# A change to a kernel

A Trainium2 kernel in raw Bass. Each change is traced through the code before it is run; then its result is given, and at the end why.

## The inputs

From the reference program:

~~~python
kernel_name = 'mk_vit_tower_d2_tok_img2048_r4_ec91c6'
~~~

The reference program's inputs, by name, type and shape:

~~~text
x: float32 [8, 256, 64, 2]
L0_tok_log_dt: float32 [256]
L0_tok_log_w_real: float32 [256, 64]
L0_tok_w_imag: float32 [256, 64]
L0_attn_W: float32 [512, 1536]
L0_attn_b: float32 [1536]
L0_ffn_Wr: float32 [8, 512]
L0_ffn_Wg: float32 [8, 352, 512]
L0_ffn_Wu: float32 [8, 352, 512]
L0_ffn_Wd: float32 [8, 512, 352]
L0_ffn_Wsg: float32 [704, 512]
L0_ffn_Wsu: float32 [704, 512]
L0_ffn_Wsd: float32 [512, 704]
L1_attn_w_qkv: float32 [1536, 512]
L1_attn_b_qkv: float32 [1536]
L1_attn_w_out: float32 [512, 512]
L1_attn_b_out: float32 [512]
L1_ffn_w1: float32 [2048, 512]
L1_ffn_w2: float32 [512, 2048]
~~~

## The kernel

This version passes the check below. Parts that the changes do not touch are left out, as marked.

~~~python
from contextlib import ExitStack
import numpy as np
import concourse.bass as bass
from concourse import mybir
F32 = mybir.dt.float32
I32 = mybir.dt.int32
BF16 = mybir.dt.bfloat16
ALU = mybir.AluOpType
ACT = mybir.ActivationFunctionType
AX = mybir.AxisListType
P = 128
B, S, D = 8, 256, 512
T = B * S
QD = D // P
# ... lines 15 to 17 left out
E, FE, FS = 8, 352, 704
NCH = -(-(E * FE + FS) // P)
GRP = 7
NG = NCH // GRP
H, HD = 16, 32
FF = 2048
# ... lines 24 to 26 left out
class Steps:
    def __init__(self, eng, sem, start=0):
        self.eng, self.sem, self.n = eng, sem, start
    def link(self, ins):
        ins.then_inc(self.sem, 1)
        self.n += 1
        self.eng.wait_ge(self.sem, self.n)
def bc(ap, shape):
    return ap.to_broadcast(shape)
def s4_stage(nc, hT, prm, xri, cst):
# ... lines 37 to 40 left out
    with ExitStack() as ctx:
        def sb(name, shape, dt=F32):
            return ctx.enter_context(nc.sbuf_tensor(name, shape, dt))
        def sem(name):
            return ctx.enter_context(nc.semaphore(name))
# ... lines 46 to 65 left out
        ps = ctx.enter_context(nc.psum_tensor("s4_ps", [P, 2, GH // 2, B, QD, 2], F32))
# ... lines 67 to 82 left out
        def _(dve):
# ... lines 84 to 157 left out
            with dve.Fori(0, NIT // 2) as it:
# ... lines 159 to 169 left out
        def _(pool):
# ... lines 171 to 181 left out
            for Cx, second, op in ((C1, 0, ALU.subtract), (C2, 1, ALU.add)):
                st.link(g.tensor_tensor(Cx[:], C[:, 0], Db[second], ALU.mult))
                st.link(g.tensor_tensor(Cw[:], C[:, 1], Db[1 - second], ALU.mult))
# ... lines 185 to 187 left out
            with pool.Fori(0, NIT // 2) as it:
# ... lines 189 to 195 left out
        def _(act):
            a = nc.scalar
            act.wait_ge(s_dve, N_FR)
            a.activation(th[:], are[:], ACT.Tanh, scale=0.5).then_inc(s_small, 1)
            for n in range(3):
                for j in range(8):
                    ins = a.activation(tab[:, 2 * n + 1, :, j], are[:], ACT.Exp, scale=float(STEP[n] * j))
                ins.then_inc(s_dec, 1)
            a.activation(sh[:], fr[:], ACT.Sin, scale=TWO_PI / 2).then_inc(s_small, 1)
            a.activation(chf[:], fr[:], ACT.Sin, scale=TWO_PI / 2, bias=cs[:, 39:40]).then_inc(s_small, 1)
            for q in range(6):
                act.wait_ge(s_ph, q + 1)
                a.activation(kk[:, q % 2], kk[:, q % 2], ACT.Sin, scale=-TWO_PI, bias=cs[:, RAD + q:RAD + q + 1]).then_inc(s_wave, 1)
            with act.Fori(0, NIT // 2) as it:
                for w in range(2):
                    act.wait_ge(s_mm[w], it + 1)
                    hs = bass.ds(it * GH + w * (GH // 2), GH // 2)
                    for ch in range(2):
                        for odd in range(2):
                            dst = hT[64 * odd:64 * odd + 64].rearrange("p q (c h two) -> p two h c q", c=B, two=2)[:, ch, hs]
                            ins = a.activation(dst, ps[64 * ch:64 * ch + 64, w, :, :, :, odd], ACT.Copy)
                    ins.then_inc(s_ev[w], 1)
        @block.tensor
        def _(pe):
            with pe.Fori(0, NIT // 2) as it:
                for w in range(2):
# ... lines 222 to 224 left out
                    for h in range(GH):
                        half = 64 * (h % 2)
                        for n, Gx in enumerate((G1, G2)):
                            mm = nc.tensor.matmul(ps[half:half + 64, w, h // 2], Et[:, w, h, :], Gx[:, w, h],
                                                  start=(n == 0), stop=(n == 1), skip_group_check=True)
                    mm.then_inc(s_mm[w], 1)
# ... lines 231 to 246 left out
class LayerNorm:
    def __init__(self, name, nc, ctx, hT, xn, ones, eps, stat_ps):
        def sb(n, shape):
            return ctx.enter_context(nc.sbuf_tensor(f"{name}_{n}", shape, F32))
        def sem(n):
            return ctx.enter_context(nc.semaphore(f"{name}_{n}"))
# ... lines 253 to 256 left out
        self.s_pair, self.s_sum, self.s_mean, self.s_xc, self.s_sq, self.s_qpair, self.s_qsum, self.s_var, self.s_std, self.s_rs, self.s_xn = (
# ... lines 258 to 267 left out
    def pe_mean(self, pe, t):
        pe.wait_ge(self.s_sum, t + 1)
        pe.wait_ge(self.s_xc, t)
        self.nc.tensor.matmul(self.ps[:, 0], self.ones[:], self.sum[:], start=True, stop=True).then_inc(self.s_mean, 1)
    def dve_center(self, dve, t):
# ... lines 273 to 276 left out
        self.nc.vector.tensor_tensor(self.xc[:], self.h(t), mean, ALU.subtract).then_inc(self.s_xc, 1)
    def act_square(self, act, t):
        act.wait_ge(self.s_xc, t + 1)
# ... lines 280 to 303 left out
def attn_stage(nc, hT, xn, ones, eps, w_d, b_d):
    with ExitStack() as ctx:
        def sb(name, shape, dt=F32):
            return ctx.enter_context(nc.sbuf_tensor("at_" + name, shape, dt))
        def sem(name):
            return ctx.enter_context(nc.semaphore("at_" + name))
        W = sb("W", [P, QD, 3 * D])
# ... lines 311 to 319 left out
        ps = ctx.enter_context(nc.psum_tensor("at_ps", [P, 2, 3, TB], F32))
# ... lines 321 to 336 left out
        def _(pool):
            with pool.Fori(0, NTB) as t:
# ... lines 339 to 341 left out
        def _(pe):
# ... lines 343 to 345 left out
            def block_of(t, last):
                pe.wait_ge(ln.s_xn, t + 1)
                for fc in range(QD):
# ... lines 349 to 354 left out
                    for m in range(3):
                        for kc in range(QD):
                            mm = nc.tensor.matmul(ps[:, p, m], W[:, kc, m * D + fc * P:m * D + fc * P + P],
                                                  xn[:, bass.ds(t, 1), kc].squeeze(1), start=(kc == 0), stop=(kc == QD - 1))
                    mm.then_inc(s_mm[p], 1)
            with pe.Fori(0, LOOP) as t:
# ... lines 361 to 363 left out
        def _(act):
# ... lines 365 to 387 left out
            with act.Fori(0, LOOP) as t:
# ... lines 389 to 391 left out
        def _(dve):
# ... lines 393 to 420 left out
            with dve.Fori(0, LOOP) as t:
                block_of(t, False)
            block_of(LOOP, True)
def moe_stage(nc, hT, xn, ones, eps, wr_d, wx_d, sel_d, id_d, tri_d):
    with ExitStack() as ctx:
        def sb(name, shape, dt=F32):
            return ctx.enter_context(nc.sbuf_tensor("mo_" + name, shape, dt))
        def sem(name):
            return ctx.enter_context(nc.semaphore("mo_" + name))
        NT = T // P
        Wr = sb("Wr", [P, QD, E])
        ident = sb("ident", [P, P])
        tri = sb("tri", [P, E, E])
        gates = sb("gates", [E + 1, T])
        with ExitStack() as rc:
            def rb(name, shape):
                return rc.enter_context(nc.sbuf_tensor("ro_" + name, shape, F32))
            lt = rb("logitsT", [E, T])
            lg = rb("scores", [P, NT, E])
            red = rb("reduced", [P, NT])
            cmp = rb("compared", [P, NT, E, E])
            eq = rb("equal", [P, NT, E, E])
            rank = rb("rank", [P, NT, E])
            stat = rc.enter_context(nc.psum_tensor("ro_stat", [P, 2, TB], F32))
            rp = rc.enter_context(nc.psum_tensor("ro_ps", [P, 4, TB], F32))
            ln = LayerNorm("ln2", nc, rc, hT, xn, ones, eps, stat)
            s_ld = rc.enter_context(nc.semaphore("ro_loaded"))
            s_ones, s_lg, s_lc, s_lt, s_ex, s_rc, s_tr, s_gc = (rc.enter_context(nc.semaphore("ro_" + n)) for n in (
# ... lines 449 to 451 left out
            with nc.Block() as block:
                @block.sync
                def _(sp):
                    sp.dma_start(Wr[:], wr_d).then_inc(s_ld, 16)
                    sp.dma_start(ident[:], id_d).then_inc(s_ld, 16)
                    sp.dma_start(tri[:], tri_d).then_inc(s_ld, 16)
                @block.gpsimd
                def _(pool):
                    with pool.Fori(0, NTB) as t:
# ... lines 461 to 463 left out
                def _(pe):
                    with pe.Fori(0, NTB) as t:
# ... lines 466 to 468 left out
                    for t in range(NTB):
                        pe.wait_ge(ln.s_xn, t + 1)
                        for kc in range(QD):
                            mm = nc.tensor.matmul(rp[0:E, t], Wr[:, kc], xn[:, t, kc], start=(kc == 0), stop=(kc == QD - 1))
                        mm.then_inc(s_lg, 1)
                    pe.wait_ge(s_lc, NTB)
                    for n in range(NT):
                        mm = nc.tensor.transpose(rp[:, 0, n * E:n * E + E], lt[:, n * P:n * P + P], ident[0:E, 0:E])
                    mm.then_inc(s_lt, 1)
                    pe.wait_ge(s_w, 1)
                    for n in range(NT):
                        mm = nc.tensor.transpose(rp[0:E, n // 4, n % 4 * P:n % 4 * P + P], lg[:, n], ident[:])
                    mm.then_inc(s_tr, 1)
                @block.scalar
                def _(act):
                    with act.Fori(0, NTB) as t:
                        ln.act_square(act, t)
                        ln.act_std(act, t)
                    for t in range(NTB):
                        act.wait_ge(s_lg, t + 1)
                        nc.scalar.activation(lt[:, t * TB:t * TB + TB], rp[0:E, t], ACT.Copy).then_inc(s_lc, 1)
# ... lines 490 to 492 left out
                def _(dve):
# ... lines 494 to 496 left out
                    with dve.Fori(0, NTB) as t:
                        ln.dve_center(dve, t)
                        ln.dve_norm(dve, t)
                    per = [P, NT, E]
                    dve.wait_ge(s_lt, 1)
                    logits = rp[:, 0, 0:NT * E].rearrange("p (n e) -> p n e", e=E)
# ... lines 503 to 509 left out
                    one, two = lg[:].unsqueeze(3).to_broadcast([P, NT, E, E]), lg[:].unsqueeze(2).to_broadcast([P, NT, E, E])
# ... lines 511 to 513 left out
                    st.link(v.tensor_tensor(eq[:], eq[:], tri[:].unsqueeze(1).to_broadcast([P, NT, E, E]), ALU.mult))
# ... lines 515 to 520 left out
                    for t in range(NTB):
                        v.tensor_copy(gates[0:E, t * TB:t * TB + TB], rp[0:E, t]).then_inc(s_gc, 1)
# ... lines 523 to 526 left out
        ps = ctx.enter_context(nc.psum_tensor("mo_ps", [P, 3, TB], F32))
        acc = ctx.enter_context(nc.psum_tensor("mo_acc", [P, QD, TB], F32))
        s_w = [sem(f"weights_loaded{w}") for w in range(2)]
        s_free = [sem(f"weights_used{w}") for w in range(2)]
        s_g, s_u, s_si, s_sg, s_hd, s_dn, s_sum, s_add = (sem(n) for n in (
# ... lines 532 to 536 left out
        def _(sp):
            with sp.Fori(0, NG // 2) as g2:
# ... lines 539 to 544 left out
        def _(pe):
            with pe.Fori(0, NG // 2) as g2:
                for w in range(2):
                    with pe.Fori(0, NTB) as t:
# ... lines 549 to 551 left out
                        def down(c):
# ... lines 553 to 555 left out
                            for q in range(QD):
                                mm = nc.tensor.matmul(acc[:, q], wx[:, w, c, 2, q * P:q * P + P], hd[:, c % 2], start=(c == 0), stop=(c == GRP - 1))
                            mm.then_inc(s_dn, 1)
                        for c in range(GRP):
                            pe.wait_ge(s_si, k0 + c)
                            for kc in range(QD):
                                mm = nc.tensor.matmul(ps[:, 0], wx[:, w, c, 0, kc * P:kc * P + P], xn[:, bass.ds(t, 1), kc].squeeze(1), start=(kc == 0), stop=(kc == QD - 1))
                            mm.then_inc(s_g, 1)
# ... lines 564 to 570 left out
                        pe.wait_ge(s_dn, k0 + GRP)
# ... lines 572 to 574 left out
        def _(act):
            with act.Fori(0, NG // 2) as g2:
                for w in range(2):
                    with act.Fori(0, NTB) as t:
# ... lines 579 to 584 left out
        def _(dve):
            v = nc.vector
            with dve.Fori(0, NG // 2) as g2:
                for w in range(2):
                    with dve.Fori(0, NTB) as t:
                        n0 = before(g2, w, t)
                        k0 = n0 * GRP
                        for c in range(GRP):
                            dve.wait_ge(s_si, k0 + (c + 1))
                            dve.wait_ge(s_u, k0 + (c + 1))
                            dve.wait_ge(s_dn, k0 + max(c - 1, 0))
# ... lines 596 to 601 left out
def lightning_stage(nc, hT, xn, ones, eps, w_d, b_d, bv_d, wo_d, bo_d, mask_d, id_d):
    with ExitStack() as ctx:
        def sb(name, shape, dt=F32):
            return ctx.enter_context(nc.sbuf_tensor("li_" + name, shape, dt))
        def sem(name):
            return ctx.enter_context(nc.semaphore("li_" + name))
        SC = S + P
        TT = TB // P
        W = sb("W", [P, QD, 3 * D])
# ... lines 611 to 615 left out
        ident = sb("ident", [P, P])
        s_ld = sem("constants_loaded")
        with ExitStack() as lc:
            stat = lc.enter_context(nc.psum_tensor("li_stat", [P, 2, TB], F32))
            ln = LayerNorm("ln3", nc, lc, hT, xn, ones, eps, stat)
            with nc.Block() as block:
                @block.sync
                def _(sp):
                    for dst, src in ((W, w_d), (Wo, wo_d), (bqk, b_d), (bv, bv_d), (bo, bo_d), (mask, mask_d), (ident, id_d)):
                        sp.dma_start(dst[:], src).then_inc(s_ld, 16)
                @block.gpsimd
                def _(pool):
                    with pool.Fori(0, NTB) as t:
# ... lines 629 to 631 left out
                def _(pe):
                    with pe.Fori(0, NTB) as t:
# ... lines 634 to 636 left out
                def _(act):
                    with act.Fori(0, NTB) as t:
# ... lines 639 to 641 left out
                def _(dve):
                    with dve.Fori(0, NTB) as t:
# ... lines 644 to 652 left out
        sc = ctx.enter_context(nc.psum_tensor("li_sc", [P, 4, TB], F32))
        av = ctx.enter_context(nc.psum_tensor("li_av", [P, 2, TB], F32))
        s_xc, s_hc, s_ht, s_tok = sem("input_copied"), sem("block_added"), sem("block_turned"), sem("block_stored")
# ... lines 656 to 663 left out
        def _(act):
            a = nc.scalar
            with act.Fori(0, NTB) as t:
                act.wait_ge(s_pj[(2 * QD + TT - 1) % 2], t * (NU // 2))
                act.wait_ge(s_ld, 7 * 16)
                a.activation(xcur[:], xn[:, bass.ds(t, 1)].squeeze(1), ACT.Copy).then_inc(s_xc, 1)
# ... lines 670 to 675 left out
                for g in range(NGR):
# ... lines 677 to 680 left out
                    a.activation(at[:, fc, b * S:b * S + S], av[:, g % 2, 0:S], ACT.Copy).then_inc(s_at, 1)
        @block.vector
        def _(dve):
            v = nc.vector
            dve.wait_ge(s_ld, 7 * 16)
            with dve.Fori(0, NTB) as t:
# ... lines 687 to 705 left out
                dve.wait_ge(s_xc, t + 1)
# ... lines 707 to 712 left out
        def _(pe):
            pe.wait_ge(s_ld, 7 * 16)
            with pe.Fori(0, NTB) as t:
# ... lines 716 to 718 left out
                pe.wait_ge(s_xc, t + 1)
                for i in range(2 * QD):
                    m, fc = i % 2, i // 2
                    dst = bank(i)
                    for kc in range(QD):
                        mm = nc.tensor.matmul(dst, W[:, kc, m * D + fc * P:m * D + fc * P + P], xcur[:, kc], start=(kc == 0), stop=(kc == QD - 1))
                    mm.then_inc(s_pj[i % 2], 1)
                for i in range(TT):
                    u = 2 * QD + i
                    dst = bank(u)
                    for kc in range(QD):
                        mm = nc.tensor.matmul(dst, xcur[:, kc, i * P:i * P + P], W[:, kc, 2 * D:3 * D], start=(kc == 0), stop=(kc == QD - 1))
                    mm.then_inc(s_pj[u % 2], 1)
                pe.wait_ge(s_pe[0], t * (NU // 2) + (2 * QD + TT) // 2)
                pe.wait_ge(s_pe[1], t * (NU // 2) + (2 * QD + TT) // 2)
                def scores(g):
                    b, fc = g // QD, g % QD
                    pe.wait_ge(s_pt, t * NGR + g)
                    for j in range(4):
                        r = slice(HD * j, HD * j + HD)
                        nc.tensor.matmul(sc[:, j, 0:S], qk[r, 1, fc, b * S:b * S + P], qk[r, 0, fc, b * S:b * S + S], start=True, stop=True, skip_group_check=True)
                        mm = nc.tensor.matmul(sc[:, j, S:SC], qk[r, 1, fc, b * S + P:b * S + S], qk[r, 0, fc, b * S + P:b * S + S], start=True, stop=True, skip_group_check=True)
                    mm.then_inc(s_sc, 1)
                def sums(g):
# ... lines 743 to 745 left out
                    for j in range(4):
# ... lines 747 to 749 left out
                        mm = nc.tensor.matmul(av[r, g % 2, P:S], vt[:, 2 * b + 1, f], pt[:, g % 2, j, S:SC], start=False, stop=True, skip_group_check=True)
                    mm.then_inc(s_av, 1)
# ... lines 752 to 757 left out
                for i in range(QD):
                    u = 2 * QD + TT + i
                    dst = bank(u)
                    for kc in range(QD):
                        mm = nc.tensor.matmul(dst, Wo[:, kc, i * P:i * P + P], at[:, kc], start=(kc == 0), stop=(kc == QD - 1))
                    mm.then_inc(s_pj[u % 2], 1)
                pe.wait_ge(s_pe[0], t * (NU // 2) + (2 * QD + TT + QD) // 2)
                pe.wait_ge(s_pe[1], t * (NU // 2) + (2 * QD + TT + QD) // 2)
                for i in range(TT):
                    u = 2 * QD + TT + QD + i
                    dst = bank(u)
                    for q in range(QD):
                        mm = nc.tensor.transpose(dst[:, q * P:q * P + P], hcur[:, q, i * P:i * P + P], ident[:])
                    mm.then_inc(s_pj[u % 2], 1)
# ... lines 772 to 774 left out
def ffn_stage(nc, htok, ones, eps, w1_d, w2_d, id_d, out_d):
    with ExitStack() as ctx:
        def sb(name, shape, dt=F32):
            return ctx.enter_context(nc.sbuf_tensor("ff_" + name, shape, dt))
        def sem(name):
            return ctx.enter_context(nc.semaphore("ff_" + name))
        NT, FK = T // P, FF // P
        NP, PW = QD * FF // 2048, 2048
        w1 = sb("w1", [P, QD, FF], BF16)
        w2 = sb("w2", [P, FK, D], BF16)
        ident = sb("ident", [P, P], BF16)
        inv = sb("inv", [P, 2])
        stats = sb("stats", [P, NT, 6])
        mv = sb("mv", [P, NT, 2])
        rstd = sb("rstd", [P, NT])
        hid = htok[:].rearrange("p b q (n f) -> p (b q) (n f)", f=D)
        with ExitStack() as wc:
            raw = [wc.enter_context(nc.sbuf_tensor(f"ff_raw{m}", [P, NP, PW], F32)) for m in range(2)]
            wk = wc.enter_context(nc.sbuf_tensor("ff_wk", [P, 2, PW], F32))
            idf = wc.enter_context(nc.sbuf_tensor("ff_idf", [P, P], F32))
            ssq = wc.enter_context(nc.sbuf_tensor("ff_ssq", [P, 2, NP], F32))
            sums = wc.enter_context(nc.sbuf_tensor("ff_sums", [P, 2], F32))
            rms = wc.enter_context(nc.sbuf_tensor("ff_rms", [P, 2], F32))
            pm = wc.enter_context(nc.psum_tensor("ff_pm", [P, 2], F32))
            s_ld = [wc.enter_context(nc.semaphore(f"ff_raw_loaded{m}")) for m in range(2)]
            s_id, s_sq, s_sm, s_ms, s_mx, s_rt, s_ch, s_st, s_sd, s_wk = (wc.enter_context(nc.semaphore("ff_" + n)) for n in (
                "ident_loaded", "squares_summed", "sums_ready", "mean_ready", "mean_held", "roots_ready", "prep_chain", "stats_ready", "std_ready", "rounded"))
            with nc.Block() as block:
                @block.sync
                def _(sp):
                    sp.dma_start(idf[:], id_d).then_inc(s_id, 16)
                    for m, src in enumerate((w1_d, w2_d)):
                        for i in range(NP):
                            sp.dma_start(raw[m][:, i], src[:, i * PW:i * PW + PW]).then_inc(s_ld[m], 16)
                @block.scalar
                def _(act):
                    a = nc.scalar
                    for m in range(2):
                        for i in range(NP):
                            act.wait_ge(s_ld[m], 16 * NP)
                            a.activation(wk[:, i % 2], raw[m][:, i], ACT.Square, accum_out=ssq[:, m, i:i + 1]).then_inc(s_sq, 1)
                            act.wait_ge(s_sq, m * NP + i + 1)
                    act.wait_ge(s_st, 1)
                    a.activation(rstd[:], mv[:, :, 1], ACT.Sqrt, bias=eps[:, 0:1]).then_inc(s_sd, 1)
                    act.wait_ge(s_mx, 1)
                    a.activation(inv[:], sums[:], ACT.Sqrt).then_inc(s_rt, 1)
                @block.tensor
                def _(pe):
                    pe.wait_ge(s_sm, 1)
                    nc.tensor.matmul(pm[:], ones[:], sums[:], start=True, stop=True).then_inc(s_ms, 1)
                @block.vector
                def _(dve):
                    v = nc.vector
                    st = Steps(dve, s_ch)
                    for n in range(NT):
                        v.bn_stats(stats[:, n], hid[:, n]).then_inc(s_ch, 1)
                        st.n += 1
                    dve.wait_ge(s_ch, st.n)
                    for n in range(NT):
                        ins = v.bn_aggr(mv[:, n], stats[:, n])
                    ins.then_inc(s_st, 1)
                    dve.wait_ge(s_sd, 1)
                    st.link(v.reciprocal(rstd[:], rstd[:]))
                    dve.wait_ge(s_id, 16)
                    v.tensor_copy(ident[:], idf[:]).then_inc(s_ch, 1)
                    st.n += 1
                    dve.wait_ge(s_sq, 2 * NP)
                    v.tensor_reduce(sums[:], ssq[:], AX.X, ALU.add).then_inc(s_sm, 1)
                    dve.wait_ge(s_ms, 1)
                    v.tensor_scalar(sums[:], pm[:], 1.0 / FF, EPS, ALU.mult, ALU.max).then_inc(s_mx, 1)
                    dve.wait_ge(s_rt, 1)
                    st.link(v.reciprocal(rms[:], inv[:]))
                    st.link(v.tensor_scalar(inv[:], inv[:], 1.0 / 127.0, None, ALU.mult))
                    for m, dst in enumerate((w1[:].rearrange("p a b -> p (a b)"), w2[:].rearrange("p a b -> p (a b)"))):
                        for i in range(NP):
                            k = wk[:, i % 2]
                            st.link(v.tensor_scalar(k, raw[m][:, i], rms[:, m:m + 1], 1.0, ALU.mult, ALU.min))
                            st.link(v.tensor_scalar(k, k, -1.0, MAGIC, ALU.max, ALU.add))
                            st.link(v.tensor_scalar(dst[:, i * PW:i * PW + PW], k, MAGIC, None, ALU.subtract))
        xf = sb("xf", [P, 2, D])
        xq = sb("xq", [P, 2, D], BF16)
        xqT = sb("xqT", [P, 2, QD, P], BF16)
        gf = sb("gf", [P, 2, FF])
        gq = sb("gq", [P, 2, FF], BF16)
        gqT = sb("gqT", [P, 2, FK, P], BF16)
        mx = sb("mx", [P, 2, 2])
        qs = sb("qs", [P, 2, 2])
        os = sb("os", [P, 2, 2])
        ot = sb("ot", [P, 2, D])
        pa = ctx.enter_context(nc.psum_tensor("ff_pa", [P, 4, 512], F32))
        po = ctx.enter_context(nc.psum_tensor("ff_po", [P, 512], F32))
        px = ctx.enter_context(nc.psum_tensor("ff_px", [P, QD, P], BF16))
        pg = ctx.enter_context(nc.psum_tensor("ff_pg", [P, FK, P], BF16))
        s_c1, s_c2 = sem("input_chain"), sem("hidden_chain")
        s_os1, s_os2 = sem("input_scale_ready"), sem("hidden_scale_ready")
        s_xq, s_xt, s_xc, s_up, s_ge, s_gq, s_gt, s_gc, s_dn, s_o = (sem(n) for n in (
            "input_rounded", "input_turned", "input_copied", "up_ready", "gelu_ready", "hidden_rounded", "hidden_turned", "hidden_copied", "down_ready", "tile_done"))
        s_out = [sem(f"tile_stored{w}") for w in range(2)]
# ... lines 873 to 880 stand in the diff
                for w in range(2):
                    sp.wait_ge(s_o, i * 2 + (w + 1))
                    sp.dma_start(out_v[:, bass.ds(i * 2 + w, 1)].squeeze(1), ot[:, w]).then_inc(s_out[w], 16)
            for w in range(2):
                sp.wait_ge(s_out[w], 16 * NT // 2)
# ... lines 886 to 893 stand in the diff
                    c[0] += 1
                    dve.wait_ge(s_c1, n * N1 + c[0])
                x, m, q = xf[:, w], mx[:, w, 0:1], qs[:, w, 0:1]
                h = hid[:, bass.ds(n, 1)].squeeze(1)
                link(v.tensor_scalar(x, h, mv[:, bass.ds(n, 1), 0], rstd[:, bass.ds(n, 1)], ALU.subtract, ALU.mult))
                link(v.tensor_reduce(m, x, AX.X, ALU.max, apply_absolute_value=True))
                link(v.tensor_scalar(m, m, EPS, None, ALU.max))
                v.tensor_scalar(os[:, w, 0:1], m, inv[:, 0:1], None, ALU.mult).then_inc(s_os1, 1)
                link(v.reciprocal(q, m))
                link(v.tensor_scalar(q, q, 127.0, None, ALU.mult))
# ... lines 904 to 911 stand in the diff
                    c[0] += 1
                    dve.wait_ge(s_c2, n * N2 + c[0])
                dve.wait_ge(s_ge, n * 4 + 4)
                x, m, q = gf[:, w], mx[:, w, 1:2], qs[:, w, 1:2]
                link(v.tensor_reduce(m, x, AX.X, ALU.max, apply_absolute_value=True))
                link(v.tensor_scalar(m, m, EPS, None, ALU.max))
                v.tensor_scalar(os[:, w, 1:2], m, inv[:, 1:2], None, ALU.mult).then_inc(s_os2, 1)
                link(v.reciprocal(q, m))
                link(v.tensor_scalar(q, q, 127.0, None, ALU.mult))
# ... lines 921 to 975 stand in the diff
        s4_stage(nc, hT, s4_prm, s4_x, s4_cst)
        xn = ctx.enter_context(nc.sbuf_tensor("xn", [P, NTB, QD, TB], F32))
        ones = ctx.enter_context(nc.sbuf_tensor("ones", [P, P], F32))
        eps = ctx.enter_context(nc.sbuf_tensor("eps", [P, 1], F32))
        with nc.Block() as block:
            @block.vector
            def _(dve):
                nc.vector.memset(ones[:], 1.0 / D)
                nc.vector.memset(eps[:], EPS)
        if upto >= 2:
            attn_stage(nc, hT, xn, ones, eps, at_w, at_b)
        if upto >= 3:
            moe_stage(nc, hT, xn, ones, eps, ro_w, mo_w, mo_sel, ident, tri)
        if upto >= 4:
            lightning_stage(nc, hT, xn, ones, eps, li_w, li_b, li_bv, li_wo, li_bo, li_mask, ident)
        if upto >= 5:
            ffn_stage(nc, xn, ones, eps, ff_w1, ff_w2, ident, out)
        else:
            s_dump = ctx.enter_context(nc.semaphore("dump"))
            with nc.Block() as block:
                @block.sync
                def _(sp):
                    src = xn[:] if upto == 4 else hT[:]
                    sp.dma_start(out.rearrange("(p a) d -> p (a d)", p=P), src.rearrange("p a b c -> p (a b c)") if upto == 4 else src.rearrange("p a b -> p (a b)")).then_inc(s_dump, 16)
                    sp.wait_ge(s_dump, 16)
def constants():
    row = np.arange(NCH * P)
    expert = np.where(row < E * FE, row // FE, E)
    sel = (expert[None, :] == np.arange(E + 1)[:, None]).astype(np.float32)
    tri = np.tril(np.ones((E, E), np.float32), -1)
    start = 2.0 ** (-2.0 ** (-(np.log2(H) - 3)))
    lam = np.exp(-np.array([start ** (i + 1) for i in range(H)], np.float32)).astype(np.float64)
    gap = np.arange(S)[None, :] - np.arange(P)[:, None]
    full = np.where(gap >= 0, lam[:, None, None] ** np.maximum(gap, 0), 0.0)
    mask = np.concatenate([full, full[:, :, :P]], 2).transpose(1, 0, 2)
    return {
        "s4_cst": s4_constants(),
        "mo_sel": sel.reshape(E + 1, NG, GRP, P),
        "ident": np.eye(P, dtype=np.float32),
        "tri": np.broadcast_to(tri, (P, E, E)),
        "li_mask": mask.astype(np.float32),
    }
def laid_out(x, L0_tok_log_dt, L0_tok_log_w_real, L0_tok_w_imag, L0_attn_W, L0_attn_b, L0_ffn_Wr, L0_ffn_Wg, L0_ffn_Wu, L0_ffn_Wd,
             L0_ffn_Wsg, L0_ffn_Wsu, L0_ffn_Wsd, L1_attn_w_qkv, L1_attn_b_qkv, L1_attn_w_out, L1_attn_b_out, L1_ffn_w1, L1_ffn_w2):
    prm, xri = s4_inputs(x, L0_tok_log_dt, L0_tok_log_w_real, L0_tok_w_imag)
    def rows(w):
        return w.reshape(-1, P, w.shape[1]).transpose(1, 0, 2)
    def units(routed, shared):
        w = np.concatenate([routed.reshape(E * FE, D), shared], 0)
        return np.pad(w, ((0, NCH * P - len(w)), (0, 0)))
    up = [units(a, b).reshape(NCH, P, QD, P).transpose(0, 3, 2, 1).reshape(NCH, P, D) for a, b in ((L0_ffn_Wg, L0_ffn_Wsg), (L0_ffn_Wu, L0_ffn_Wsu))]
    down = units(L0_ffn_Wd.transpose(0, 2, 1), L0_ffn_Wsd.T).reshape(NCH, P, D)
    return {
        "s4_prm": prm, "s4_x": xri,
        "at_w": rows(L0_attn_W), "at_b": L0_attn_b.reshape(3, QD, P).transpose(2, 0, 1),
        "ro_w": rows(L0_ffn_Wr.T), "mo_w": np.stack([*up, down], 2),
        "li_w": rows(L1_attn_w_qkv.T), "li_b": L1_attn_b_qkv[:2 * D].reshape(2, QD, P).transpose(2, 0, 1),
        "li_bv": np.broadcast_to(L1_attn_b_qkv[2 * D:], (P, D)), "li_wo": rows(L1_attn_w_out.T), "li_bo": L1_attn_b_out.reshape(QD, P).T,
        "ff_w1": rows(L1_ffn_w1.T).reshape(P, -1), "ff_w2": rows(L1_ffn_w2.T).reshape(P, -1),
    }
def kernel(**inputs):
    import concourse.bacc as bacc
    from concourse.bass_utils import run_bass_kernel_spmd
    arrays = {k: np.ascontiguousarray(v) for k, v in (laid_out(**{k: np.asarray(v) for k, v in inputs.items()}) | constants()).items()}
    nc = bacc.Bacc("TRN2", target_bir_lowering=False, num_devices=1)
    aps = {k: nc.dram_tensor("in_" + k, a.shape, mybir.dt.from_np(a.dtype), kind="ExternalInput").ap() for k, a in arrays.items()}
    out = nc.dram_tensor("out", (T, D), F32, kind="ExternalOutput").ap()
    build(nc, out=out, **aps)
    r = run_bass_kernel_spmd(nc, [{"in_" + k: a for k, a in arrays.items()}], core_ids=[0])
    return r.results[0]["out"].reshape(B, S, D)
~~~

## The check

Each version is built for the chip and then run in the instruction-level simulator with its race detector on. The run must end, and the outputs must be finite and agree with the reference within bounds. A version can fail by a data race, a semaphore race, a deadlock, NaN or inf, wrong values, a read of memory that it has not written, or a refusal by the build. The simulator fills memory that was never written with NaN and refuses most reads of bytes that still belong to an earlier tile.

## Change 1, to the kernel above

~~~diff
--- before.py
+++ after.py
@@ -873,8 +873,9 @@
         out_v = out_d.rearrange("(n p) d -> p n d", p=P)
         block = ctx.enter_context(nc.Block())
         N1, N2 = 6, 5
-        def tile_of(i, w):
-            return i * 2 + w
+        def stored_before(eng, n, w):
+            if not isinstance(n, int) or n >= 2:
+                eng.wait_ge(s_out[w], n * 8 - 8 * w)
         @block.sync
         def _(sp):
             with sp.Fori(0, NT // 2) as i:
@@ -886,8 +887,7 @@
         @block.vector
         def _(dve):
             v = nc.vector
-            def first(i, w):
-                n = i * 2 + w
+            def first(n, w):
                 c = [0]
                 def link(ins):
                     ins.then_inc(s_c1, 1)
@@ -904,8 +904,7 @@
                 link(v.tensor_scalar(x, x, q, MAGIC, ALU.mult, ALU.add))
                 assert c[0] == N1
                 v.tensor_scalar(xq[:, w], x, MAGIC, None, ALU.subtract).then_inc(s_xq, 1)
-            def second(i, w):
-                n = i * 2 + w
+            def second(n, w):
                 c = [0]
                 def link(ins):
                     ins.then_inc(s_c2, 1)
@@ -921,55 +920,84 @@
                 link(v.tensor_scalar(x, x, q, MAGIC, ALU.mult, ALU.add))
                 assert c[0] == N2
                 v.tensor_scalar(gq[:, w], x, MAGIC, None, ALU.subtract).then_inc(s_gq, 1)
-            def third(i, w):
-                n = i * 2 + w
+            def third(n, w):
                 dve.wait_ge(s_dn, n + 1)
                 dve.wait_ge(s_os2, n + 1)
-                dve.wait_ge(s_out[w], i * 16)
+                stored_before(dve, n, w)
                 v.scalar_tensor_tensor(out=ot[:, w], in0=po[:], scalar=os[:, w, 1:2], in1=hid[:, bass.ds(n, 1)].squeeze(1), op0=ALU.mult, op1=ALU.add).then_inc(s_o, 1)
-            with dve.Fori(0, NT // 2) as i:
-                for w in range(2):
-                    first(i, w)
-                    second(i, w)
-                    third(i, w)
+            def step(n, w, ahead=True, behind=True):
+                if ahead:
+                    first(n + 1, 1 - w)
+                if behind:
+                    third(n - 1, 1 - w)
+                second(n, w)
+            first(0, 0)
+            step(0, 0, behind=False)
+            with dve.Fori(0, NT // 2 - 1) as i:
+                step(i * 2 + 1, 1)
+                step(i * 2 + 2, 0)
+            step(NT - 1, 1, ahead=False)
+            third(NT - 1, 1)
         @block.scalar
         def _(act):
             a = nc.scalar
-            with act.Fori(0, NT // 2) as i:
-                for w in range(2):
-                    n = i * 2 + w
-                    act.wait_ge(s_xt, n + 1)
-                    a.activation(xqT[:, w], px[:], ACT.Copy).then_inc(s_xc, 1)
-                    act.wait_ge(s_os1, n + 1)
-                    for c in range(4):
-                        act.wait_ge(s_up, n * 4 + (c + 1))
-                        a.activation(gf[:, w, c * 512:c * 512 + 512], pa[:, c], ACT.Gelu, scale=os[:, w, 0:1]).then_inc(s_ge, 1)
-                    act.wait_ge(s_gt, n + 1)
-                    a.activation(gqT[:, w], pg[:], ACT.Copy).then_inc(s_gc, 1)
+            def rise(n, w):
+                act.wait_ge(s_xt, n + 1)
+                a.activation(xqT[:, w], px[:], ACT.Copy).then_inc(s_xc, 1)
+                act.wait_ge(s_os1, n + 1)
+                if not isinstance(n, int) or n >= 2:
+                    act.wait_ge(s_gq, n - 1)
+                for c in range(4):
+                    act.wait_ge(s_up, n * 4 + (c + 1))
+                    a.activation(gf[:, w, c * 512:c * 512 + 512], pa[:, c], ACT.Gelu, scale=os[:, w, 0:1]).then_inc(s_ge, 1)
+            def turn(n, w):
+                act.wait_ge(s_gt, n + 1)
+                a.activation(gqT[:, w], pg[:], ACT.Copy).then_inc(s_gc, 1)
+            rise(0, 0)
+            rise(1, 1)
+            turn(0, 0)
+            with act.Fori(0, NT // 2 - 1) as i:
+                for k in range(2):
+                    rise(i * 2 + (2 + k), k)
+                    turn(i * 2 + (1 + k), 1 - k)
+            turn(NT - 1, 1)
         @block.tensor
         def _(pe):
-            with pe.Fori(0, NT // 2) as i:
-                for w in range(2):
-                    n = i * 2 + w
-                    pe.wait_ge(s_xq, n + 1)
+            def rise(n, w):
+                pe.wait_ge(s_xq, n + 1)
+                for q in range(QD):
+                    mm = nc.tensor.transpose(px[:, q], xq[:, w, q * P:q * P + P], ident[:])
+                mm.then_inc(s_xt, 1)
+                pe.wait_ge(s_xc, n + 1)
+                for c in range(4):
+                    if not isinstance(n, int) or n >= 1:
+                        pe.wait_ge(s_ge, n * 4 - (3 - c))
                     for q in range(QD):
-                        mm = nc.tensor.transpose(px[:, q], xq[:, w, q * P:q * P + P], ident[:])
-                    mm.then_inc(s_xt, 1)
-                    pe.wait_ge(s_xc, n + 1)
-                    for c in range(4):
-                        pe.wait_ge(s_ge, n * 4)
-                        for q in range(QD):
-                            mm = nc.tensor.matmul(pa[:, c], xqT[:, w, q], w1[:, q, c * 512:c * 512 + 512], start=(q == 0), stop=(q == QD - 1))
-                        mm.then_inc(s_up, 1)
-                    pe.wait_ge(s_gq, n + 1)
-                    for q in range(FK):
-                        mm = nc.tensor.transpose(pg[:, q], gq[:, w, q * P:q * P + P], ident[:])
-                    mm.then_inc(s_gt, 1)
-                    pe.wait_ge(s_gc, n + 1)
-                    pe.wait_ge(s_o, n)
-                    for q in range(FK):
-                        mm = nc.tensor.matmul(po[:], gqT[:, w, q], w2[:, q], start=(q == 0), stop=(q == FK - 1))
-                    mm.then_inc(s_dn, 1)
+                        mm = nc.tensor.matmul(pa[:, c], xqT[:, w, q], w1[:, q, c * 512:c * 512 + 512], start=(q == 0), stop=(q == QD - 1))
+                    mm.then_inc(s_up, 1)
+            def turn(n, w):
+                pe.wait_ge(s_gq, n + 1)
+                pe.wait_ge(s_gc, n)
+                for q in range(FK):
+                    mm = nc.tensor.transpose(pg[:, q], gq[:, w, q * P:q * P + P], ident[:])
+                mm.then_inc(s_gt, 1)
+            def fall(n, w):
+                pe.wait_ge(s_gc, n + 1)
+                pe.wait_ge(s_o, n)
+                for q in range(FK):
+                    mm = nc.tensor.matmul(po[:], gqT[:, w, q], w2[:, q], start=(q == 0), stop=(q == FK - 1))
+                mm.then_inc(s_dn, 1)
+            rise(0, 0)
+            rise(1, 1)
+            turn(0, 0)
+            with pe.Fori(0, NT // 2 - 1) as i:
+                for k in range(2):
+                    rise(i * 2 + (2 + k), k)
+                    turn(i * 2 + (1 + k), 1 - k)
+                    fall(i * 2 + k, k)
+            turn(NT - 1, 1)
+            fall(NT - 2, 0)
+            fall(NT - 1, 1)
 def build(nc, s4_prm, s4_x, s4_cst, at_w, at_b, ro_w, mo_w, mo_sel, ident, tri, li_w, li_b, li_bv, li_wo, li_bo, li_mask, ff_w1, ff_w2, out, upto=5):
     with ExitStack() as ctx:
         hT = ctx.enter_context(nc.sbuf_tensor("hT", [P, QD, T], F32))
~~~

### Trace

1. The hunks in order.
 - `tile_of` goes; `stored_before(eng, n, w)` arrives, a wait on `s_out[w]`.
 - `first` and `second` take `n` instead of `i` (buffers xf, xq, mx, qs, os, gf, gq; semaphores s_c1, s_c2, s_xq, s_gq).
 - `third` takes `n` and uses `stored_before` (po, os, ot, hid; s_dn, s_os2, s_o).
 - The Vector loop becomes `first(0)`, `step(0)`, a 7-trip loop of two steps, then a tail.
 - The Scalar block splits into `rise` and `turn` (px, xqT, pa, gf, pg, gqT), with a new wait on s_gq.
 - The TensorE block splits into `rise`, `turn` and `fall`, with a per-bank wait on s_ge and a new wait on s_gc.
 - No shape, allocation or operand changes.

2. Constants: T = 2048, so NT = 16 tiles; loops over `NT // 2 - 1` make 7 trips. The Vector steps cover n = 0, then 1..14, then 15. TensorE does rise 0 and 1, rise 2..15 in the loop; turn 0, then 1..14, then 15; fall 0..13, then 14 and 15. Every tile is handled once per function.

3. `stored_before` gives `n * 8 - 8 * w`. For n = 2i, w = 0 that is 16i; for n = 2i+1, w = 1 it is 16i+8-8 = 16i. Both match the removed `i * 16`. First trip: third(0, 0) waits for 0. Middle, third(7, 1): 56-8 = 48, the stores of tiles 1, 3, 5. Last, third(15, 1): 120-8 = 112, seven stores. Each `ot[:, w]` has at most one store in flight, since the next `s_o` for that w follows this wait. As the Trainium skill's DMA page states, only the full 16 means that the data has landed, and these counts are full multiples with one DMA outstanding per semaphore. This closes.

4. Chain counters: does running first(n+1) before second(n) disturb `n * N1 + c[0]`? s_c1 is incremented only by `first`, s_c2 only by `second`, and each runs in increasing n. first(1) waits for 7..12 after first(0) left 6. Counts agree.

5. Reuse by the look-ahead: first(n+2) rewrites `xf[:, w]`, `xq[:, w]` and `os[:, w, 0:1]`. On the Vector queue it follows second(n), which opens with `dve.wait_ge(s_ge, n * 4 + 4)`. Reaching that count implies that all four Gelu operations of tile n have read the scale, and before them `s_up`, `s_xc`, `s_xt` and `s_xq` of tile n. The reuse is ordered.

6. gf reuse: ACT rise(n) waits `s_gq >= n - 1`, that is second(n-2) complete, before writing `gf[:, w]`. For n = 2 the value is 1, satisfied by second(0). For pa, `n * 4 - (3 - c)` with n = 1, c = 0 is 1 and with c = 3 is 4: each bank waits for exactly its own previous Gelu. Both close.

7. gqT and pg: turn(n) on TensorE waits `s_gc >= n`, so pg has been copied out. ACT turn(n) writes `gqT[:, w]` last used by fall(n-2). In TensorE order fall(n-2) precedes rise(n+1) but follows turn(n-1); turn(n) comes later in the next k, so `s_gt >= n + 1` follows fall(n-2). That access is ordered, provided that the queues advance.

8. Do the queues advance? This needs the waits in order for the first loop trip. TensorE: rise(0), rise(1), turn(0), then k = 0: rise(2), turn(1), fall(0). Vector: first(0), first(1), second(0), then step(1): first(2), third(0), second(1).

9. The prologue. first(0) and first(1) raise s_xq to 2. TensorE rise(0) and rise(1) are served by ACT rise(0) and rise(1); second(0) waits s_ge >= 4 and raises s_gq to 1. TensorE turn(0) waits s_gq >= 1 and s_gc >= 0, raises s_gt to 1; ACT turn(0) raises s_gc to 1. All these complete.

10. Loop, i = 0. Vector first(2) raises s_xq to 3. TensorE rise(2) waits s_xq >= 3, then ACT rise(2) (needing s_gq >= 1) copies px and runs the four Gelu operations. TensorE then enters turn(1): `pe.wait_ge(s_gq, n + 1)` with n = 1, so s_gq >= 2. The second increment of s_gq comes from second(1).

11. Where is second(1) on the Vector queue? In `step`, `if behind: third(n - 1, 1 - w)` stands before `second(n, w)`. So third(0) is first, and it opens with `dve.wait_ge(s_dn, n + 1)`, that is s_dn >= 1. s_dn is incremented only in `fall`, and fall(0) is printed after `turn(i * 2 + (1 + k), 1 - k)` in the TensorE loop.

12. Could another fall run earlier? The TensorE prologue has only rise, rise, turn; no `fall` precedes the loop. Could s_gq reach 2 otherwise? Only `second` increments it. The cycle is: TensorE turn(1) waits for second(1), which waits behind third(0), which waits for fall(0), which waits behind turn(1). Each is a wait in program order on one engine, so the cycle holds on every schedule. ACT meanwhile sits in turn(1) on s_gt >= 2, and the sync queue sits on s_o >= 1.

13. Other places: TensorE rise(2) writes px while ACT turn(0) may still read pg, with no wait on s_gc between. px is 4 x 128 x 2 = 1024 bytes and pg 4096 bytes. If the allocator packed these without rounding to 2 KiB banks, they would meet in one bank, which the Trainium skill's PSUM page calls a collision. With rounding the sizes are 4+1+1+2 = 8 banks and are disjoint. The printed lines do not show which, so this is only possible.

14. Weighing: the count checks, buffer reuse and store waits all close. The wait cycle of steps 10 to 12 is certain on every schedule; the bank question is conditional on an unseen allocator. The forecast is that the run stops with s_gq at 1 and s_dn at 0, before any tile is stored.

Verdict before the run: it deadlocks (chance of passing: 3 in 100).

### Result

The version deadlocked.

~~~text
DeadlockException: Deadlock detected!
simulate(): machine quiescent with 6 timeline(s) still parked — deadlock:
  Core 0: DVE waits for PE, PE waits for DVE.
  The program has branches, so an instruction said to be still to come may never run.
  Core 0: DVE is stuck at I-3141 (EventSemaphore, just before kernel.py:927): ff_down_ready (Sem225) is 0 and must be >= 1. PE I-3534 (Matmult, kernel.py:988) would add 1, but comes 33 instructions after I-3499, where PE is stuck; 3 more instructions would add to it.
  Core 0: PE is stuck at I-3499 (RegisterAlu, just before kernel.py:982): ff_hidden_rounded (Sem222) is 1 and must be >= 2. DVE I-3180 (TensorScalarPtr, kernel.py:922) would add 1, but comes 16 instructions after I-3141, where DVE is stuck; 2 more instructions would add to it.
  Core 0: SP is stuck at I-3785 (FusedRegOps, just before kernel.py:884): ff_tile_done (Sem226) is 0 and must be >= 1. DVE I-3145 (TensorScalarPtr, kernel.py:927) would add 1, but comes 3 instructions after I-3141, where DVE is stuck; 3 more instructions would add to it.
  Core 0: ACT is stuck at I-3353 (Activation, kernel.py:955): ff_hidden_turned (Sem223) is 1 and must be >= 2. PE I-3516 (Matmult, kernel.py:982) would add 1, but comes 16 instructions after I-3499, where PE is stuck; 2 more instructions would add to it.
  Core 0: PL is stuck at I-3676 (EventSemaphore): barrier_Pool_Activation_PE_DVE_SP_gather (Sem96) is 0 and must be >= 4. SP I-3673 (Drain) would add 1, but comes 9 instructions after I-3785, where SP is stuck; 3 more instructions would add to it.
~~~

## Trying a fix

Steps 10 to 12 found it: DVE holds in third(0) with ff_down_ready 0 of 1, PE in turn(1) with ff_hidden_rounded 1 of 2. Vector must issue second(n) before third(n - 1); swapping inside step also mends the tail, whose TensorE order is the same.

~~~diff
--- before.py
+++ after.py
@@ -929,7 +929,7 @@
                 if ahead:
                     first(n + 1, 1 - w)
+                second(n, w)
                 if behind:
                     third(n - 1, 1 - w)
-                second(n, w)
             first(0, 0)
             step(0, 0, behind=False)
~~~

second(n) then needs only Gelu n, so turn(n), fall(n - 1) and third(n - 1) follow in turn, up to tile 15. second(n) writes the other half of os than third(n - 1) reads, and s_os2 may run one ahead, but its extra increment follows the counted one on the same engine. Left over are the px and pg bank question of step 13 and any race that the deadlock hid; both look unlikely. Chance of passing: 87 in 100.

The patched version passed the check.

The run confirms that `second(n, w)` before `third(n - 1, 1 - w)` cures the deadlock, in the loop and in the tail; the patched version was not run on a chip. The swap adds no order between the engines: `third(n - 1)` needs `fall(n - 1)`, which already stood behind `turn(n)` and so behind `second(n)`. No look-ahead is given up.

## Why change 1 failed

Each engine runs its waits in program order, so an increment queued behind a wait cannot come until that wait is met; the two queue orders in the code decide the case. Before the change, Vector finished `third` of a tile before it began the next, and TensorE kept the same order, so no wait stood ahead of work that it needed.

A chip would hang as well (not run): the Trainium skill's hang page names an unsatisfiable set of semaphore waits as a cause.

The trace in hindsight. The forecast of a deadlock was right, and steps 10 to 12 decided it and hold; the values in step 14 are those that the message prints. Step 13 rested on an allocator that is not printed. Its suspected access, `rise` writing px while Scalar's `turn` may read pg, stands unchanged in the patched version, where the check reported no fault.

To carry over. When a loop is software-pipelined across engines, write out each queue's order for the prologue, a steady trip and the tail, and check that no stage waits for a result whose producer needs a later stage of that same queue. Here `third` of one tile had to stand behind `second` of the next, because TensorE puts `fall` behind `turn` in that way.
